# A change to a kernel

A Trainium2 kernel in Tile. Each change is traced through the code before it is run; then its result is given, and at the end why.

## The inputs

The reference program's inputs, by name, type and shape:

~~~text
x: float32 [2, 256, 56, 56]
L0_conv_w_g: float32 [8, 16, 256]
L0_conv_b_g: float32 [8, 16]
L0_conv_w_theta: float32 [8, 16, 256]
L0_conv_b_theta: float32 [8, 16]
L0_conv_w_phi: float32 [8, 16, 256]
L0_conv_b_phi: float32 [8, 16]
L0_conv_w_out: float32 [256, 128]
L0_conv_b_out: float32 [256]
L0_conv_gamma: float32 [256]
L0_conv_beta: float32 [256]
L0_conv_running_mean: float32 [256]
L0_conv_running_var: float32 [256]
L1_attn_W_attn: float32 [256, 768]
L1_attn_W_proj: float32 [256, 256]
L1_ffn_gate_w: float32 [256, 8]
L1_ffn_gate_b: float32 [8]
L1_ffn_W1: float32 [8, 256, 512]
L1_ffn_b1: float32 [8, 512]
L1_ffn_W2: float32 [8, 512, 256]
L1_ffn_b2: float32 [8, 256]
~~~

## The kernel

This version passes the check below. Parts that the changes do not touch are left out, as marked.

~~~python
from collections import deque
from contextlib import ExitStack
from functools import partial
import concourse.bass as bass
import concourse.tile as tile
from concourse import mybir
from concourse.masks import make_identity
from concourse._compat import with_exitstack
F32 = mybir.dt.float32
U32 = mybir.dt.uint32
I32 = mybir.dt.int32
AF = mybir.ActivationFunctionType
ALU = mybir.AluOpType
AX = mybir.AxisListType
PSUM = bass.MemoryType.PSUM
PE = mybir.EngineType.PE
# ... lines 17 to 43 left out
):
    nc = tc.nc
    P = 128
    B, C, N = x.shape
    NH = C // P
    CI = w_out.shape[0]
    G = 8
    HEADS = 4
    HS = C // HEADS
# ... lines 53 to 55 left out
    NCH = -(-N // P)
    W = 448
    NB = N // W
    QB = 512
    STARTS = list(range(0, N, QB))
    if N - STARTS[-1] < 2 * P and len(STARTS) > 1:
        STARTS[-1] -= P
    SEGS = list(zip(STARTS, STARTS[1:] + [N]))
    NS = len(SEGS)
    TOKEN, SLOT, MEAN, RSTD = range(C + E, C + E + 4)
    XW = C + E + 4
    LH = E // HEADS
# ... lines 68 to 71 left out
    MIXED = MOST0 + E
    NBLK = (2 * B * N + E * (P - 1)) // P
    GB = 3
    EARLY = 2
# ... lines 76 to 88 left out
    def pairs(first=0, end=NCH):
# ... lines 90 to 94 left out
    const = ctx.enter_context(tc.tile_pool(name="const", bufs=1))
# ... lines 96 to 103 left out
    def rows(name):
# ... lines 105 to 111 left out
    xds = [
        nc.dram_tensor(f"x_slots{b}", (blocks * P, words), F32, kind="Internal").ap()
# ... lines 114 to 117 left out
    NSUM = B * NH * NB
    sum_d = nc.dram_tensor("sums", (NSUM, 2, W), F32, kind="Internal").ap()
# ... lines 120 to 130 left out
    with tc.tile_pool(name="c_w", bufs=1) as cw, tc.tile_pool(name="c_s", bufs=2) as cs, tc.tile_pool(
        name="c_big", bufs=5, space=PSUM
    ) as cbig, tc.tile_pool(name="c_acc", bufs=1, space=PSUM) as cacc:
        xr = [cw.tile([P, NCH, C + 2], F32, name=f"xr{b}") for b in range(B)]
        xs = [cw.tile([P, NH, N], F32, name=f"x{b}") for b in range(B)]
# ... lines 136 to 170 left out
        wat = const.tile([P, NH, 2 * C], F32, name="wat")
# ... lines 172 to 212 left out
        same = cw.tile([P, NH, C], F32, name="same")
# ... lines 214 to 224 left out
        def quarter(q):
            return slice(1 + q * Q, 1 + (q + 1) * Q)
# ... lines 227 to 324 left out
        def apply(b, meanwhile):
            wf, sh = folded[b]
            waiting = 0
            for n, m, k in pairs():
                cp = cbig.tile([P, 2, C], F32, tag="big", name=f"cp_{b}_{n}")
                for a in range(m):
                    for c in range(NH):
                        nc.tensor.matmul(
                            cp[:k, a, :],
                            xs[b][:, c, (n + a) * P : (n + a) * P + k],
# ... lines 335 to 350 left out
        first = fold(0, gram(0, iter(())))
        second = fold(1, gram(1, first))
        for _ in first:
            pass
        apply(0, second)
        for _ in second:
# ... lines 357 to 366 left out
    ones = ones_t[:, :P]
# ... lines 368 to 382 left out
    own = const.tile([P, 1], F32, name="own")
    nc.gpsimd.iota(
        own, pattern=[[0, 1]], base=0, channel_multiplier=1,
# ... lines 386 to 394 left out
    row = const.tile([E, 1], F32, name="row")
    nc.gpsimd.iota(
        row, pattern=[[0, 1]], base=0, channel_multiplier=1,
# ... lines 398 to 403 left out
    idxs = [const.tile([P, 2, NCH], U32, name=f"idx{b}") for b in range(B)]
# ... lines 405 to 412 left out
    sums = const.tile([P, NSUM, 2 * W // P], F32, name="sums")
    good = const.tile([1, 2], I32, name="good")
    fits = const.tile([P, 1], F32, name="fits")
    def empty_slots(b):
        nc.sync.dma_start(
            out=xds[b].rearrange("(n p) w -> p n w", p=P),
            in_=fill[:, : xds[b].shape[1]].unsqueeze(1).to_broadcast(
                [P, xds[b].shape[0] // P, xds[b].shape[1]]
            ),
        )
    def layer1(nm, general):
        with ExitStack() as whole:
# ... lines 425 to 427 left out
            pm = pool(whole, "m", bufs=2, space=PSUM)
            bg = pool(whole, "bg", bufs=2)
            g1 = pool(whole, "g1", bufs=1)
            ring, score_banks = [], []
            def bank(name, shape=(P, 512)):
                turn = ring[0] % 4 if ring else 0
                if turn > 1:
                    ring[0] += 1
                    flat = score_banks[0].tile([P, 2, 512], F32, tag="sc", name=f"{name}_{nm}")[:, 0]
                    if shape[2:]:
                        return flat[:, : shape[1] * shape[2]].rearrange("p (a w) -> p a w", a=shape[1])
                    return flat[:, : shape[1]]
# ... lines 440 to 445 stand in the diff
                for c in range(NH):
                    nc.tensor.matmul(gpc, ones, gw[:, c], start=(c == 0), stop=(c == NH - 1))
                for c in range(NH):
                    nc.vector.scalar_tensor_tensor(gwc[:, c], gpc, -1.0 / C, gw[:, c], ALU.mult, ALU.add)
                    nc.vector.tensor_copy(
                        wv[:, c, :, HS:], gwc[:, c].rearrange("p (h e) -> p h e", h=HEADS)
                    )
            def turn_gate(place):
# ... lines 454 to 460 left out
                nc.scalar.copy(wT, tp)
                return wT
            def fold_gate(place, wT):
# ... lines 464 to 470 left out
                nc.scalar.copy(wpr[:, :, C:], wg)
            def project_qkv(b, qT, kT, v, px):
                def tiles(s):
                    return s[0] // P, -(-s[1] // P)
                todo = deque(p for s in SEGS for p in pairs(*tiles(s)))
# ... lines 476 to 488 left out
                def transpose(s, n, m, k):
# ... lines 490 to 501 left out
                    o, wp = n * P - SEGS[s][0], (m - 1) * P + k
                    nc.scalar.copy(px[:, s % 2, :, o : o + wp], tp[:, :, :wp])
                def query_key(s, which, hp):
                    first, end = SEGS[s]
                    w = end - first
                    ps = bank(f"qk_{b}_{s}_{which}_{hp}")
                    d0 = which * C + hp * P
                    for c in range(NH):
                        nc.tensor.matmul(
                            ps[:, :w],
                            wat[:, c, d0 : d0 + P],
                            px[:, s % 2, c, :w],
                            start=(c == 0),
                            stop=(c == NH - 1),
# ... lines 516 to 521 stand in the diff
                    o = n * P - SEGS[s][0]
                    for c in range(NH):
                        nc.tensor.matmul(
                            ps[:k, : C + E],
                            px[:, s % 2, c, o : o + k],
                            wv[:, c].rearrange("p h d -> p (h d)"),
                            start=(c == 0),
                            stop=(c == NH - 1),
                        )
                    half = (C + E) // NH
                    for hp in range(NH):
                        nc.scalar.copy(
                            v[hp][:k, n].rearrange("p a d -> p (a d)"),
                            ps[:k, hp * half : (hp + 1) * half],
                        )
                    first, end = tiles(SEGS[s])
                    if n + 1 < end:
                        return
                    full = [n for n in range(first, end) if chunk(n) == P]
                    for f, e, k in ((first, first + len(full), P), (first + len(full), end, chunk(end - 1))):
                        for hp in range(NH if f < e else 0):
                            c0 = C + 2 * hp * LH
                            nc.vector.tensor_tensor(
                                ts[b][:k, f:e, c0 : c0 + 2 * LH].rearrange("p n (a e) -> p n a e", a=2),
                                v[hp][:k, f:e, :, HS:],
                                ts[b][:k, f:e, SLOT : SLOT + 1].unsqueeze(3).to_broadcast(
                                    [k, e - f, 2, LH]
                                ),
                                ALU.mult,
                            )
                    read[b] = end == NCH
                def xs(s):
                    return [partial(transpose, s, *p) for p in pairs(*tiles(SEGS[s]))] if s < NS else []
                def qks(s):
# ... lines 556 to 562 stand in the diff
                for first, m, k in (*pairs(0, ready), *pairs(ready)):
                    while done() < (first + m - 1) * P + k:
                        yield False
                    yield "pe"
                    for n in range(first, first + m):
                        o = n * P
                        ps = bank(f"pp_{b}_{n}")
                        for c in range(NH):
                            nc.tensor.matmul(
                                ps[:k, : C + E], qT[:, c, o : o + k], wpr[:, c, :],
# ... lines 573 to 575 left out
                        nc.vector.tensor_tensor(t, t, ps[:k, : C + E], ALU.add)
                        if b == 0:
                            nc.sync.dma_start(out=rest_d[:k, n], in_=t[:, :C])
                    if b == 0:
                        queue.appendleft(closer(b, first, m, k))
                    else:
                        queue.insert(len(queue) - 1, closer(b, first, m, k))
# ... lines 583 to 585 left out
            unclosed = [NCH] * B
            spare = [0.0]
            def closer(b, first, m, k):
                for n in range(first, first + m):
                    stats(b, n, 1, k, bg, f"o{nm}{b}")
                    spare[0] -= 0.25
                    unclosed[b] -= 1
                    yield True
            def attend(qT, kT, v, fst, fs, psc, py, open_batch, visit, between, clock, later, finished):
                steps = []
                for b, i in ((b, i) for b in range(B) for i in range(NB)):
# ... lines 597 to 608 left out
                    for hp in range(NH):
                        if (b, i, hp) == (B - 1, NB - 1, NH - 1):
# ... lines 611 to 614 left out
                sts, accs, yps, single, summed = {}, {}, {}, {}, set()
                turns = [fst.tile([P, NH, 2, HS], F32, tag=f"turn{k}", bufs=1, name=f"turn{k}_{nm}") for k in range(2)]
                keep10 = fst.tile([P, P], F32, tag="keep", bufs=1, name=f"keep10_{nm}")
                for r in (0, HS):
                    nc.sync.dma_start(out=keep10[r : r + HS], in_=keep01[HS - r : 2 * HS - r])
                zeros = fill[:, : HS // 2].bitcast(mybir.dt.bfloat16)
                busy = {(r, c): 0 for r in range(2) for c in range(2)}
                def turned(i, j):
                    off = j * P - i * W
                    return 0 if i < 2 else {(0, P): 1, (0, 3 * P): 2, (1, 3 * HS): 1}.get((i % 2, off), 0)
                def halves(i, j):
                    off = j * P - i * W
                    return [
                        (half, (half + (turned(i, j) > 0)) % 2, max(0, off + half * HS if off >= 0 else 0))
                        for half in range(2)
                        if half * HS < chunk(j) and off + half * HS < W
                    ]
                def in_turn(products):
                    done = []
                    while products:
                        p = min(products, key=lambda p: (busy[p[:2]], p[2]))
                        products.remove(p)
# ... lines 637 to 641 left out
                        busy[q] = 0
                def turn_rows(b, i):
                    for j in range(NCH):
                        if j * P < (i + 1) * W and turned(i, j):
                            to = turns[turned(i, j) - 1]
                            for half, at, _ in halves(i, j):
                                for hp in range(NH):
                                    nc.sync.dma_start(
                                        out=to[at * HS : (at + 1) * HS, hp],
                                        in_=v[hp][half * HS : (half + 1) * HS, j, :, :HS],
                                    )
                def scores(n):
                    b, i, hp, j, first, last, order = steps[n]
                    q0 = i * W
                    off = j * P - q0
                    c0, c1 = max(0, off), min(W, off + P)
                    sn = f"{nm}{b}_{hp}_{i}_{j}"
                    ps = psc.tile([P, 2, 512], F32, tag="sc", name=f"sc_{sn}")
                    parts = halves(i, j)
                    products = []
                    for half, to, first_col in parts:
                        for a in range(2):
                            rows, dst = slice(a * HS, (a + 1) * HS), slice(to * HS, (to + 1) * HS)
                            keys = kT[hp][rows, j * P + half * HS : j * P + (half + 1) * HS]
                            if first_col > c0:
                                products.append(
                                    (a, to, (first_col - c0) // 4, (
                                        ps[dst, a, c0:first_col], zeros[rows], zeros[rows],
                                    ))
                                )
                            products.append(
                                (a, to, W - first_col, (
                                    ps[dst, a, first_col:W], keys, qT[rows, hp, q0 + first_col : q0 + W],
                                ))
                            )
                    for to, left, right in in_turn(products):
                        nc.tensor.matmul(to, left, right, start=True, stop=True)
                    st = fst.tile([P, 2, W], F32, tag="st", name=f"st_{sn}")
                    rows = slice(min(p[1] for p in parts) * HS, (max(p[1] for p in parts) + 1) * HS)
                    k = rows.stop - rows.start
                    nc.scalar.activation(st[rows, :, c0:], ps[rows, :, c0:W], AF.Exp, scale=SCALE)
                    if off > -P:
                        keep = keep10 if turned(i, j) else keep01
                        nc.vector.tensor_tensor(
                            st[rows, :, c0:c1],
                            st[rows, :, c0:c1],
                            keep[rows, c0 - off : c1 - off].unsqueeze(1).to_broadcast([k, 2, c1 - c0]),
                            ALU.mult,
                        )
                    if first:
                        single[b, hp, i] = st
                    elif (b, hp, i) in single:
                        one = single.pop((b, hp, i))
                        acc = accs[b, hp, i] = fs.tile([P, 2, W], F32, tag="acc", name=f"acc_{sn}")
                        nc.vector.tensor_tensor(acc[:, :, c0:], one[:, :, c0:], st[:, :, c0:], ALU.add)
                        if c0:
                            nc.vector.tensor_copy(acc[:, :, :c0], one[:, :, :c0])
                    else:
                        acc = accs[b, hp, i]
                        nc.vector.tensor_tensor(
                            acc[rows, :, c0:], acc[rows, :, c0:], st[rows, :, c0:], ALU.add
                        )
                    sts[n] = st
                def values(n):
                    b, i, hp, j, first, last, order = steps[n]
                    c0 = max(0, j * P - i * W)
                    sn = f"{nm}{b}_{hp}_{i}"
                    st = sts.pop(n)
                    if first:
                        yps[b, hp, i] = py.tile([P, 2, 512], F32, tag="y", name=f"yp_{sn}")
                    yp = yps[b, hp, i]
                    later_rows = {p[1] for o in order[order.index(j) + 1 :] for p in halves(i, o)}
                    products = []
                    for half, at, first_col in halves(i, j):
                        first_col = c0 if first else first_col
                        rows = slice(at * HS, (at + 1) * HS)
                        for a in range(2):
                            of = turns[turned(i, j) - 1][rows, hp, a] if turned(i, j) else v[hp][rows, j, a, :HS]
                            products.append(
                                (at, a, W - first_col, (
                                    yp[a * HS : (a + 1) * HS, at, first_col:W],
                                    of, st[rows, a, first_col:], at not in later_rows,
                                ))
                            )
                    for to, left, right, end in in_turn(products):
                        nc.tensor.matmul(to, left, right, start=first, stop=end)
                    if last:
                        yh = qT[:, hp, i * W : (i + 1) * W]
                        both = accs[b, hp, i]
                        if (b, hp, i) not in summed:
                            both = fst.tile([P, 2, W], F32, tag="st", name=f"both_{sn}")
                        nc.scalar.copy(both, yp[:, :, :W])
                        nc.gpsimd.tensor_tensor(yh, both[:, 0], both[:, 1], ALU.add)
                        del yps[b, hp, i]
                def sum_rows(b, hp, i):
                    acc = accs[b, hp, i]
                    summed.add((b, hp, i))
                    sp = bank(f"sp_{b}_{hp}_{i}")
                    flat = acc.rearrange("p a w -> p (a w)")
                    for g in range(4):
                        nc.tensor.matmul(
                            sp[g * 32 : (g + 1) * 32, : W // 2], ones[:, :32],
# ... lines 744 to 760 stand in the diff
                    later.append((clock[0] + 4, invert, b, hp, i, yh))
                def invert(b, hp, i, yh):
                    r = (b * NH + hp) * NB + i
                    sn = f"{nm}{b}_{hp}_{i}"
                    back = fs.tile([P, 2 * W // P], F32, tag="back", name=f"back_{sn}")
                    nc.vector.reciprocal(back, sums[:, r])
                    nc.sync.dma_start(
                        out=inv_d[r].rearrange("a (p f) -> (a p) f", p=HS), in_=back
                    )
                    rb = fs.tile([P, W], F32, tag="rb", bufs=3, name=f"rb_{sn}")
                    for a in range(2):
# ... lines 772 to 778 stand in the diff
                    later.append((clock[0] + 2, hand_on, b, hp, i, yh))
                def hand_on(b, hp, i, yh):
                    finished[b][hp] = (i + 1) * W
                def due(now):
                    while later and (now is None or later[0][0] <= now):
                        _, task, b, hp, i, yh = later.pop(0)
                        task(b, hp, i, yh)
                        later.sort(key=lambda e: e[0])
                def room(n):
                    _, i, _, j, first, _, _ = steps[n]
                    off = j * P - i * W
                    width = W - max(0, off)
                    return (
                        2 * 0.75 * width / W
                        - (0.42 if off > -P else 0)
                        - (0 if first else 0.07 + 1.02 * width / W)
                    )
                ends = {s[:2]: n for n, s in enumerate(steps)}
                LAG, BEHIND, FREED = 3, 2, 4
                visits = {BEHIND: (0, -1, NH - 1)}
                for n, s in enumerate(steps):
                    if s[5]:
                        change = s[0] + 1 < B and s[1:3] == (NB - 1, 0)
                        visits[n + 1 + (FREED + LAG if change else BEHIND)] = s[:3]
# ... lines 803 to 814 stand in the diff
                    if n < len(steps):
                        b, i = steps[n][:2]
                        if n == 0 or steps[n - 1][0] != b:
                            open_batch(b)
                        between(b, i, ends[b, i] - n, (steps[n][3] + 1) * P > i * W + 1, room(n))
                    late = n >= LAG and steps[n - LAG][4]
                    if n >= LAG:
                        due(clock[0])
# ... lines 823 to 830 stand in the diff
                        values(n - LAG)
                sum_rows(final[0], final[2], final[1])()
                return due
            def attend_general(b, qT, kT, v):
                QW = 112
                NQ = N // QW
                QP = QW // 2
                GRP = 8
                with ExitStack() as inner:
                    sst = pool(inner, f"s_st{b}", bufs=2)
                    ss = pool(inner, f"s_s{b}", bufs=2)
                    psc = pool(inner, f"s_sc{b}", bufs=1, space=PSUM)
                    py = pool(inner, f"s_y{b}", bufs=1, space=PSUM)
                    px = pool(inner, f"s_m{b}", bufs=3, space=PSUM)
# ... lines 845 to 850 left out
                    for hp in range(NH):
                        nc.gpsimd.memset(v[hp][:, :, :, HS : HS + 1], 1.0)
                    def spread(ps, col, pw, n, parts=P):
                        for t in range(n):
                            nc.tensor.matmul(
                                ps[:parts, t * pw : (t + 1) * pw],
# ... lines 857 to 861 left out
                    def scores(h, i):
                        hp, r0 = h // 2, HS * (h % 2)
                        q0 = i * QW
                        nk = -(-(q0 + QW) // P)
                        full = max(0, (q0 - P) // P + 1) if q0 >= P else 0
                        sn = f"{b}_{h}_{i}"
                        st = sst.tile([P, NCH, QW], F32, tag="st", name=f"gst_{sn}")
                        rm = ss.tile([P, QW], F32, tag="rm", name=f"rm_{sn}")
                        nc.gpsimd.memset(rm, LOWEST)
                        q = qT[r0 : r0 + HS, hp, q0 : q0 + QW]
                        def product(dst, j, c0):
                            k = chunk(j)
                            nc.tensor.matmul(
                                dst[:k],
                                kT[hp][r0 : r0 + HS, j * P : j * P + k],
                                q[:, c0:],
                                start=True,
                                stop=True,
                            )
                        for j0 in range(0, full, 2):
                            m = min(2, full - j0)
                            ps = psc.tile([P, 512], F32, tag="sc", name=f"gsc_{sn}_{j0}")
                            for jj in range(m):
                                product(ps[:, jj * QW : (jj + 1) * QW], j0 + jj, 0)
                            nc.scalar.copy(
                                st[:, j0 : j0 + m, :].rearrange("p a q -> p (a q)"), ps[:, : m * QW]
                            )
                            for jj in range(m):
                                nc.vector.tensor_tensor(rm, rm, st[:, j0 + jj, :], ALU.max)
                        for j in range(full, nk):
                            k = chunk(j)
                            off = j * P - q0
                            c0, c1 = max(0, off), min(QW, off + P)
                            ps = psc.tile([P, 512], F32, tag="sc", name=f"gsc_{sn}_{j}")
                            product(ps[:, c0:QW], j, c0)
                            nc.vector.tensor_tensor(
                                st[:k, j, c0:c1], ps[:k, c0:c1], tri[:k, c0 - off : c1 - off], ALU.add
                            )
                            if c1 < QW:
                                nc.vector.tensor_copy(st[:k, j, c1:], ps[:k, c1:QW])
                            nc.vector.tensor_tensor(
                                rm[:k, c0:], rm[:k, c0:], st[:k, j, c0:], ALU.max
                            )
                        return h, i, full, nk, st, rm
                    def exponentials(state):
                        h, i, full, nk, st, rm = state
                        sn = f"{b}_{h}_{i}"
                        tp = px.tile([P, 512], F32, tag="m", name=f"gtp_{sn}")
# ... lines 910 to 913 left out
                        mx = ss.tile([P, 2], F32, tag="mx", name=f"mx_{sn}")
# ... lines 915 to 920 left out
                        mb = px.tile([P, 512], F32, tag="m", name=f"mb_{sn}")
                        spread(mb, mx, QP, 2)
                        for j0 in range(0, full, GRP):
# ... lines 924 to 928 left out
                            nc.scalar.activation(part, part, AF.Exp, scale=SCALE)
                        for j in range(full, nk):
                            c0 = max(0, j * P - i * QW)
                            part = st[: chunk(j), j, c0:]
                            nc.vector.tensor_tensor(part, part, mb[: chunk(j), c0:QW], ALU.subtract)
                            nc.scalar.activation(part, part, AF.Exp, scale=SCALE)
                    def values(state):
                        h, i, full, nk, st, rm = state
                        hp, r0 = h // 2, HS * (h % 2)
                        sn = f"{b}_{h}_{i}"
                        yp = py.tile([P, 512], F32, tag="y", name=f"gyp_{sn}")
                        for j in range(nk):
                            c0 = max(0, j * P - i * QW)
                            k = chunk(j)
                            nc.tensor.matmul(
                                yp[: HS + 1, c0:QW],
                                v[hp][:k, j, h % 2, : HS + 1],
                                st[:k, j, c0:],
# ... lines 947 to 949 left out
                        ys = ss.tile([P, QW], F32, tag="ys", name=f"gys_{sn}")
                        nc.scalar.copy(ys[: HS + 1], yp[: HS + 1, :QW])
                        sp = px.tile([P, 512], F32, tag="m", name=f"gsp_{sn}")
                        for a in range(2):
                            nc.tensor.transpose(
                                sp[:QP, a : a + 1],
                                ys[HS : HS + 1, a * QP : (a + 1) * QP],
                                ident[HS : HS + 1, HS : HS + 1],
# ... lines 958 to 960 left out
                        rb = px.tile([P, 512], F32, tag="m", name=f"gyrb_{sn}")
# ... lines 962 to 985 left out
            def choose(b, f, e, step):
# ... lines 987 to 993 left out
                shape = [P, e - f, E]
# ... lines 995 to 1075 left out
            def dispatch(b):
# ... lines 1077 to 1137 left out
                first = few("first")
# ... lines 1139 to 1142 left out
                slot = g1.tile([P, NCH, E], F32, tag="both", name=f"slot_{nm}{b}")
# ... lines 1144 to 1210 left out
                def first_blocks():
# ... lines 1212 to 1223 left out
                    step = g1.tile([P, MIXED], F32, tag="step", name=f"step_{nm}{b}")
# ... lines 1225 to 1230 left out
                def last_blocks():
# ... lines 1232 to 1294 left out
                    step = g1.tile([P, MIXED - FULL0], F32, tag="step", name=f"step_{nm}{b}")
# ... lines 1296 to 1358 left out
            def experts(w1s, w2s, b2s, ex, es, ps6, between, need, written, settle, decide):
# ... lines 1360 to 1408 left out
                        to = ex.tile([P, GB], U32, tag="to", bufs=4, name=f"to_{nm}_{g}")
# ... lines 1410 to 1416 left out
                def inputs(n, group):
# ... lines 1418 to 1421 left out
                    rows = xb[g] if n < EARLY * GB else xb[:, g, :C]
# ... lines 1423 to 1600 left out
            def finish(b, oy, bufs):
                t = ts[b]
                def fetch(n, m, k):
# ... lines 1604 to 1608 left out
                    rows = res[:k, :m]
# ... lines 1610 to 1643 left out
                def add(n, m, k, ys, rows):
                    to = ys[0][:k] if b else rows
                    for a in range(m):
                        for c, y in enumerate(ys):
                            nc.vector.scalar_tensor_tensor(
                                to[:, a], y[:k, a], wts[b][:k, n + a, c : c + 1],
                                to[:, a] if c else rows[:, a], ALU.mult, ALU.add,
                            )
                        yield True
                def store(n, m, k, ys, rows, via=nc.sync):
# ... lines 1654 to 1657 left out
                    rows = ys[0][:k] if b else rows
# ... lines 1659 to 1711 left out
            def judge():
                while not ranked[B - 1]:
# ... lines 1714 to 1725 left out
                nc.tensor.matmul(gdp[:1, :1], tiles[:, 2:3], ones[:, 0:1], start=True, stop=True)
# ... lines 1727 to 1738 left out
            def pull(n=1, every=False):
                while n > 0:
                    for g in list(queue):
                        if g in held and not every:
                            continue
# ... lines 1744 to 1751 left out
            def products():
                for b, g in enumerate(batches):
                    if projected[b]:
                        continue
                    r = "pe" if g in held else advance(g)
                    while r is True and not projected[b]:
                        r = advance(g)
                    if r == "pe":
                        advance(g)
                        return
            projected, placed, ranked, sent = ([False] * B for _ in range(4))
            side, worked, scattered = deque(), [0], []
            gathered, stored, turn = [0], [0], [0]
            first, early_rows, scatter_rows, judged = [], [], [], []
            last_pool, hots = [], []
            def tokens(b, qT, done):
                yield from project_out(b, qT, done)
                projected[b] = True
                yield from dispatch(b)
                if b == 0:
                    w1s = room(f"w1s_{nm}").rearrange("p (c e h) -> p c e h", c=NH, e=E)
                    first.append(w1s)
# ... lines 1774 to 1778 left out
                    while not read[B - 1]:
# ... lines 1780 to 1792 left out
            for b in range(B):
# ... lines 1794 to 1801 left out
            end = whole.enter_context(ExitStack())
            spread_rows = whole.enter_context(ExitStack())
            px = pool(early_w, "px", bufs=1).tile([P, 2, NH, QB], F32, name=f"px_{nm}")
            kT, v = [], []
            for hp, stack in enumerate((early_w, att)):
                aw = pool(stack, f"aw{hp}", bufs=1)
                kT.append(aw.tile([P, N], F32, name=f"kT{hp}_{nm}"))
                v.append(aw.tile([P, NCH, HEADS // NH, HS + LH], F32, name=f"v{hp}_{nm}"))
            w2s, b2s, loads = [], [], deque()
            v0 = v[0].rearrange("p n a d -> p (n a d)")
            for k, place in enumerate((px.rearrange("p s c q -> p (s c q)"), kT[0], v0)):
# ... lines 1813 to 1816 left out
            for c, place in enumerate((kT[0], v0)):
                t = place[:, E * C : E * (C + P)].rearrange("p (e d) -> p e d", e=E)
                b2s.append(t)
                for e in range(E):
                    loads.append((True, t[:, e], b2[e, c * P : (c + 1) * P].partition_broadcast(P)))
            def load_w2(last):
                while loads and (last or not loads[0][0]):
                    _, t, w = loads.popleft()
                    nc.sync.dma_start(out=t, in_=w)
                    yield True
            aq = pool(end, "aq", bufs=1, side="right")
            qT = aq.tile([P, NH, N], F32, name=f"qT_{nm}")
            due = None
            if general:
# ... lines 1831 to 1837 stand in the diff
                    if b:
                        queue.append(choose_early(b))
                    queue.append(tokens(b, qT, lambda: N))
                    while not projected[b]:
                        pull(every=True)
            else:
                fst = pool(att, "fst", bufs=5)
                fs = pool(end, "fs", bufs=2, side="right")
                psc = pool(att, "psc", bufs=2, space=PSUM)
                score_banks.append(psc)
                py = pool(att, "py", bufs=1, space=PSUM)
                projections = [project_qkv(b, qT, kT, v, px) for b in range(B)]
# ... lines 1850 to 1871 stand in the diff
                    return psc.tile([P, 2, 512], F32, tag="sc", name=f"{name}_{nm}").rearrange(
                        "p a w -> p (a w)"
                    )[:, : shape[1] * (shape[2] if shape[2:] else 1)].rearrange(
                        "p (a w) -> p a w", a=shape[1] if shape[2:] else 1
                    )
                centre_gate(lambda *a: place(*a)[:, 0])
                wT = turn_gate(place)
                nc.scalar.activation(warm, eps5[:1], AF.Exp)
                keys = qks(0)
                for piece in keys[:2]:
                    piece()
                fold_gate(place, wT)
                for piece in keys[2:]:
                    piece()
                def open_batch(b):
                    batches.append(tokens(b, qT, lambda: min(finished[b])))
                    if b:
# ... lines 1889 to 1894 stand in the diff
                        assert ranked[0]
                        early_ids.extend(experts_of(0))
                    if last and hp + 1 == NH:
                        nc.scalar.activation(warm, eps5[:1], AF.Gelu)
                        while len(early_rows) < 2:
                            pull(every=True)
                        now = [partial(early_input, n, qT) for n in range(2)]
# ... lines 1902 to 1912 stand in the diff
                        pull()
                def between(b, i, left, cut, room):
                    if b == B - 1 and i == NB - 1 and left < NH * NCH - 2:
                        now = load_w2(left < NCH - 4)
                        for _ in range(1 if left > NCH - 4 else 2):
# ... lines 1918 to 1925 stand in the diff
                )
            att.close()
            def closing():
                if not general:
                    while finished[B - 1][NH - 1] < N:
                        until = turn[0] + (3 if later[0][0] - clock[0] > 2 else 1)
                        while turn[0] < until:
                            yield False
                        clock[0] = max(clock[0], later[0][0])
                        due(clock[0])
                    while not projected[B - 1]:
                        yield False
                    queue.append(judge())
                end.close()
# ... lines 1940 to 1942 left out
            with ExitStack() as moe:
# ... lines 1944 to 1959 left out
                def need(b):
                    while not sent[b]:
# ... lines 1962 to 1977 left out
                def meanwhile():
                    gathered[0] = stored[0] = 0
                    turn[0] += 1
                    if placed[1] and not sent[1]:
                        pull(2 + turn[0] % 2, every=True)
                    else:
                        pull(
                            4 if worked[0] >= MIXED or projected[1] and not sent[1] or not chosen[0] else 2, every=True
# ... lines 1986 to 1996 left out
                with tc.manual_schedule(engines={PE, DVE, POOL, SP, ACT}):
                    experts(
                        first[0], w2s, b2s, ex, es, ps6,
                        meanwhile, need, written, settle, decide,
                    )
    def late():
        b = B - 1
# ... lines 2004 to 2006 left out
        ) as lp:
            for n in range(DIRECT, NBLK):
# ... lines 2009 to 2027 left out
                b2e = lt.tile([P, C], F32, tag="b2", name=f"b2_{n}")
                nc.sync.dma_start(
                    out=b2e, in_=b2[bass.ds(e, 1)].rearrange("o d -> (o d)").partition_broadcast(P)
# ... lines 2031 to 2036 left out
                to = lt.tile([P, 1], U32, tag="to", name=f"to_{n}")
# ... lines 2038 to 2044 left out
                nc.scalar.copy(xT, tp)
# ... lines 2046 to 2117 left out
def kernel(**inputs):
# ... lines 2119 to 2122 left out
    B, C, HH, WW = a["x"].shape
# ... lines 2124 to 2150 left out
    for name, value in given.items():
        value = np.ascontiguousarray(value)
        arrays[f"in_{name}_dram"] = value
        args.append(
            nc.dram_tensor(
# ... lines 2156 to 2158 left out
    args.append(nc.dram_tensor("out_0_dram", (B, C, HH * WW), F32, kind="ExternalOutput").ap())
# ... lines 2160 to 2163 left out
~~~

## The check

Each version is built for the chip and then run in the instruction-level simulator with its race detector on. The run must end, and the outputs must be finite and agree with the reference within bounds. A version can fail by a data race, a semaphore race, a deadlock, NaN or inf, wrong values, a read of memory that it has not written, or a refusal by the build. The simulator fills memory that was never written with NaN and refuses most reads of bytes that still belong to an earlier tile. Tile gives a tile its slot at its first write; tiles of one tag take their slots in the order in which the code first writes them, while other ready work may be reordered; a deadlock over slots is found when the kernel is built.

## Change 1, to the kernel above

~~~diff
--- before.py
+++ after.py
@@ -440,6 +440,11 @@
                 if ring:
                     ring[0] += 1
                 return pm.tile(list(shape), F32, tag="m", name=f"{name}_{nm}")
+            def two_banks(name, own):
+                if own:
+                    return [pm.tile([P, 512], F32, tag="m", name=f"{name}{x}_{nm}") for x in range(2)]
+                ps = score_banks[0].tile([P, 2, 512], F32, tag="sc", name=f"{name}_{nm}")
+                return [ps[:, 0], ps[:, 1]]
             def centre_gate(place):
                 gp = place("gp", (P, 512))
                 gpc = gp[:, :E]
@@ -516,6 +521,27 @@
                         )
                     to = kT[hp] if which else qT[:, hp]
                     nc.scalar.copy(to[:, first:end], ps[:, :w])
+                def quarters(s):
+                    first, end = SEGS[s]
+                    w = end - first
+                    for turn in range(2 * NH):
+                        which, hp = turn % 2, turn // 2
+                        d0 = which * C + hp * P
+                        halves = two_banks(f"qk4_{b}_{s}_{which}_{hp}", turn + 1 == 2 * NH)
+                        for c in range(NH):
+                            for r in range(2):
+                                rows = slice(r * HS, (r + 1) * HS)
+                                for o in range(0, P, HS):
+                                    nc.tensor.matmul(
+                                        halves[r][o : o + HS, :w],
+                                        wat[rows, c, d0 + o : d0 + o + HS],
+                                        px[rows, s % 2, c, :w],
+                                        start=(c == 0),
+                                        stop=(c == NH - 1),
+                                    )
+                        to = (kT[hp] if which else qT[:, hp])[:, first:end]
+                        nc.scalar.copy(to, halves[0][:, :w])
+                        nc.vector.tensor_tensor(to, to, halves[1][:, :w], ALU.add)
                 def value(s, n):
                     k = chunk(n)
                     ps = bank(f"v_{b}_{n}", (P, 512))
@@ -556,7 +582,7 @@
                     return [partial(query_key, s, which, hp) for which in range(2) for hp in range(NH)]
                 def vs(s):
                     return [partial(value, s, n) for n in range(*tiles(SEGS[s]))]
-                return xs, qks, vs
+                return xs, qks, vs, quarters
             read = [False] * B
             def project_out(b, qT, done):
                 ready = (NB - 1) * W // P if b else NCH
@@ -744,17 +770,30 @@
                             flat[:, g * W // 2 : (g + 1) * W // 2], start=True, stop=True,
                         )
                     return partial(store_sums, b, hp, i, sp)
+                def sum_quarters(b, hp, i):
+                    acc = accs[b, hp, i]
+                    sp = two_banks(f"sp_{b}_{hp}_{i}", hp > 0)
+                    for r in range(2):
+                        rows = slice(r * HS, (r + 1) * HS)
+                        for a in range(2):
+                            nc.tensor.matmul(
+                                sp[r][a * HS : (a + 1) * HS, :W], ones[rows, :HS], acc[rows, a],
+                                start=True, stop=True,
+                            )
+                    line = fs.tile([P, W], F32, tag="rb", bufs=3, name=f"line_{nm}{b}_{hp}_{i}")
+                    nc.scalar.copy(line, sp[0][:, :W])
+                    nc.vector.tensor_tensor(line, line, sp[1][:, :W], ALU.add)
+                    follow(b, hp, i, line, HS)
                 def store_sums(b, hp, i, sp):
+                    line = fs.tile([P, W], F32, tag="rb", bufs=3, name=f"line_{nm}{b}_{hp}_{i}")
+                    nc.scalar.copy(line[:, : W // 2], sp[:, : W // 2])
+                    follow(b, hp, i, line[:, : W // 2], 32)
+                def follow(b, hp, i, line, step):
                     yh = qT[:, hp, i * W : (i + 1) * W]
                     r = (b * NH + hp) * NB + i
-                    sn = f"{nm}{b}_{hp}_{i}"
-                    line = fs.tile([P, W], F32, tag="rb", bufs=3, name=f"line_{sn}")
-                    nc.scalar.copy(line[:, : W // 2], sp[:, : W // 2])
-                    split = sum_d[r].rearrange("a (h w) -> (a h) w", h=2)
-                    for g in range(4):
-                        nc.sync.dma_start(
-                            out=split[g : g + 1], in_=line[g * 32 : g * 32 + 1, : W // 2]
-                        )
+                    split = sum_d[r].rearrange("a (h w) -> (a h) w", w=line.shape[1])
+                    for g in range(split.shape[0]):
+                        nc.sync.dma_start(out=split[g : g + 1], in_=line[g * step : g * step + 1])
                     nc.sync.dma_start(
                         out=sums[:, r], in_=sum_d[r].rearrange("a (p f) -> (a p) f", p=HS)
                     )
@@ -772,7 +811,8 @@
                         nc.sync.dma_start(
                             out=rb[a * HS : (a + 1) * HS], in_=inv_d[r, a].partition_broadcast(HS)
                         )
-                    later.append((clock[0] + 6, partial(scale, rb), b, hp, i, yh))
+                    loading = b == B - 1 and i == NB - 1
+                    later.append((clock[0] + (9 if loading else 6), partial(scale, rb), b, hp, i, yh))
                 def scale(rb, b, hp, i, yh):
                     nc.vector.tensor_tensor(yh, yh, rb, ALU.mult)
                     spare[0] -= 0.6
@@ -803,12 +843,8 @@
                 final = visits.pop(len(steps) + BEHIND)
                 visits[len(steps) + 1] = final
                 for n in range(len(steps) + LAG):
-                    copy_sums = None
                     if n in visits:
                         visit(*visits[n])
-                        b, i, hp = visits[n]
-                        if i >= 0 and visits[n] != final:
-                            copy_sums = sum_rows(b, hp, i)
                         aligned()
                     if n + 1 < len(steps) and n > LAG and steps[n][2] == 0 and steps[n - LAG - 1][2] == 0 and steps[n - LAG - 1][4]:
                         turn_rows(*steps[n][:2])
@@ -823,8 +859,8 @@
                         clock[0] += 1
                     if n >= LAG and not late:
                         values(n - LAG)
-                    if copy_sums:
-                        copy_sums()
+                    if n in visits and visits[n][1] >= 0 and visits[n] != final:
+                        sum_quarters(visits[n][0], visits[n][2], visits[n][1])
                     if n < len(steps):
                         scores(n)
                     if late:
@@ -1831,7 +1867,7 @@
                 centre_gate(bank)
                 fold_gate(bank, turn_gate(bank))
                 for b in range(B):
-                    xs, qks, vs = project_qkv(b, qT, kT, v, px)
+                    xs, qks, vs, _ = project_qkv(b, qT, kT, v, px)
                     for piece in xs(0) + [p for s in range(NS) for p in qks(s) + vs(s) + xs(s + 1)]:
                         piece()
                     attend_general(b, qT, kT, v)
@@ -1850,22 +1886,20 @@
                 finished = [[0] * NH for b in range(B)]
                 clock, later, tick = [0], [], [0]
                 def ahead(b, i, hp):
-                    xs, qks, vs = projections[b]
+                    xs, _, vs, _ = projections[b]
                     if i < 0:
                         return vs(0), xs(1)
                     if i + 1 < NS:
-                        if hp == 0:
-                            return qks(i + 1), xs(i + 2)[:1]
                         after = projections[b + 1][0](0) if i + 2 == NS and b + 1 < B else []
-                        return vs(i + 1), xs(i + 2)[1:] + after
+                        return vs(i + 1), xs(i + 2) + after
                     if b + 1 == B:
                         return [], []
-                    xs, qks, vs = projections[b + 1]
+                    xs, qks, vs, _ = projections[b + 1]
                     if hp == 0:
                         return qks(0) + vs(0), xs(1)[:1]
                     return [], xs(1)[1:]
                 att.enter_context(tc.manual_schedule(engines={PE, DVE, POOL, SP, ACT}))
-                xs, qks, vs = projections[0]
+                xs, qks, vs, _ = projections[0]
                 for piece in xs(0):
                     piece()
                 def place(name, shape):
@@ -1889,6 +1923,12 @@
                         queue.append(choose_early(b))
                     queue.append(batches[b])
                 def visit(b, i, hp):
+                    if hp == 0 and 0 <= i and i + 1 < NS:
+                        projections[b][3](i + 1)
+                        if i + 2 == NS:
+                            for _ in range(2):
+                                products()
+                        return make_room()
                     now, then = ahead(b, i, hp)
                     last = b + 1 == B and i + 1 == NB
                     if last and hp == 0:
@@ -1902,11 +1942,13 @@
                     ring.append(0)
                     for piece in now:
                         piece()
-                    for _ in range(2):
+                    for _ in range(4 if hp and 0 <= i < NS - 2 else 2):
                         products()
                     for piece in then:
                         piece()
                     ring.clear()
+                    make_room()
+                def make_room():
                     spare[0] = min(spare[0] + 2.0, 2.0)
                     while spare[0] > 0.3:
                         spare[0] -= 0.8 if placed[0] and not sent[0] else 0.5
@@ -1918,8 +1960,9 @@
                             next(now, None)
                     tick[0] += 1
                     spare[0] = min(spare[0], 1.0) + room
-                    if spare[0] > -0.8:
-                        spare[0] -= 0.35
+                    sending = placed[0] and not sent[0]
+                    if spare[0] > (-0.9 if sending else -0.8):
+                        spare[0] -= 0.3 if sending else 0.35
                         pull()
                 due = attend(
                     qT, kT, v, fst, fs, psc, py, open_batch, visit, between, clock, later, finished
~~~

### Trace

1. Hunks in order.
- `two_banks`: two "m" tiles of `pm` (bufs=2) if `own`, else both banks of one "sc" tile of `psc` (bufs=2).
- `quarters(s)`: q/k projection of a segment as 64x64 array tiles into two banks, then ScalarE copy and VectorE add into `kT`/`qT`.
- `project_qkv` returns four values.
- `sum_quarters`, `follow`: column sums of `acc` in two banks, a "rb" tile `line`, DMAs to `sum_d`.
- `invert`: delay 9 for the last block.
- Main loop: `sum_rows` with `copy_sums` replaced by `sum_quarters` after `values`.
- General path, `ahead`, `xs, qks, vs, _`: unpacking; at hp 0 `qks(i+1)` and `xs(i+2)[:1]` are dropped.
- `visit`: `quarters(i+1)` at hp 0; new `products()` counts; `make_room`.
- `between`: pacing constants.

2. Shapes. `keys[:2]`, `h // 2` and HS rows in halves of P fit C=256, NH=2, HS=64. W=448. N is left out; with N=3136, NB=7 and STARTS end at 3072, moved to 2944, so NS=7 and w is at most 512.

3. `quarters` operands. r=1: `wat[64:128, c, ...]` and `px[64:128, ...]` both start at partition 64; the output starts at o=0 or 64. Each row tile r has its own bank, `halves[r]`, so two row tiles never write one bank. Both forms of `two_banks` give separate 2 KiB banks.

4. Accumulation in `quarters`. In bank r two groups are open, o=0 (quadrants 0,1) and o=64 (quadrants 2,3), both with `start=(c == 0)`. Does the second start clear the first's bits? The Trainium skill, "PSUM — Partial Sum Buffer", gives the zero region as bank times written quadrants, and calls groups in different quadrants independent. The c=1 matmuls therefore add. The sum of both halves covers all 256 channels, as `query_key` did. The add has one PSUM input. turn 0..3 gives (q,0),(k,0),(q,1),(k,1), all four.

5. Slots. Turns 0 to 2 take "sc"; each is written, copied and added before the next is traced, and `scores` evacuates its `ps` inside the same call. Turn 3 takes both "m" slots, both read within the turn. An "m" tile left with later-traced readers would deadlock this. `project_out` reads `ps` before its next yield, and `copy_sums`, which held `sp` across `between`, is gone. Yields inside `dispatch` are left out.

6. Timing of `quarters(i+1)`. The old `ahead` returned `qks(i+1)` as `now` at the same visit (b,i,0), so `qT` and `kT` columns are written at the same place. Its input `px[:, (i+1)%2]`: `xs(1)` at visit i=-1; `xs(i+2)` whole at visit (i,1), after `vs(i+1)`. It overwrites the slot of segment i, whose `quarters` ran at (i-1,0) and `vs` at (i-1,1). `quarters(i+2)` reads it at (i+1,0), after. For i=5, `xs(7)` is empty and `after` puts segment 0 of the next batch in slot 0, while `vs(6)` reads slot 0 first as `now`; unchanged order. For batch 1, `xs(1)[:1]` and `[1:]` come at visits (0,6,0),(0,6,1), before `quarters(1)` at (1,0,0). The dropped `xs(i+2)[:1]` is recovered by the unsliced list.

7. `sum_quarters` arithmetic. `sp[r][a*64:(a+1)*64, :448]` is the sum over rows r of `acc[:, a]`, 448 fp32 within a bank, each start and stop. The add gives head a's sum on partitions a*64 on. `follow` with width 448: h=1, `split` has 2 rows, read from `line[0]` and `line[64]`. For the final block, width 224, h=2, 4 rows at step 32, as before. Every partition of `line` is written.

8. The removed call to `sum_rows` also did `summed.add((b, hp, i))`; `sum_quarters` does not. In `values` at `last`: `both = accs[...]`, replaced by a fresh "st" tile if not summed. Does the copy `nc.scalar.copy(both, yp[:, :, :W])` overwrite `acc` before the sums are read? With not summed it writes the fresh tile, so `acc` stays intact.

9. Order by numbers. Last step s; visit at n = s+1+2 = s+3; `values(n - LAG)` = `values(s)` at the same n. Before: `sum_rows` ran first, marked summed, and `both` reused `acc`. Now `values(s)` runs first, then `sum_quarters`; so every block takes a fresh "st" tile. This path existed already for `change` (visit at s+8) and for the final block.

10. Does the extra "st" tile fit in `fst` bufs=5? At n=s+3, before `scores(n)`: live are st of s+1 and s+2, awaiting `values`; st(s) is consumed by the matmuls just traced. `both` makes a fourth at most, read by the GpSimd add at once. st(s+1) is `first`, held in `single` until `scores(s+2)`, already traced. `scores(s+3)` then takes a slot. At n=s+4 `late` holds: `scores(s+4)` precedes `values(s+1)`, so s+1..s+4 are live, 4, with `both` released by an earlier-traced add. Five slots suffice without waiting on later work.

11. "acc" slots, `fs` bufs=2. acc of the block ending at s is read at n=s+3; the next acc is written at `scores(s+2)` in the other slot; the third comes a whole block later. For `change`, the sum is at s+8, the same n as before, now after `values` but before `scores(n)`, as the old `sum_rows` was. `sum_quarters` at hp 0 takes an "sc" tile before `scores(n)`, evacuated in-call; at hp 1 both "m" slots.

12. "rb" slots, bufs=3. `line` is released by DMAs traced at once. `rb` is held until `scale`. With delay 9 for (1,6,0): its `rb` is scaled before the final `line` is written, the final `line` is transient, then the final `rb`; block (1,5,1) was scaled a block earlier. Three slots hold, and a waiting write would wait only on earlier-traced readers. `later` is sorted after each task, and `closing` drains it until `finished[B-1][NH-1]` reaches N; hp 0 is queued earlier with the same delays and so hands on first.

13. Pacing. More `products()` calls only advance `project_out`, gated by `done()`. The early return skips `ring.append(0)`, so `bank` uses `pm` only. `assert ranked[0]` at the last block and the `while` loops depend on counts in left-out lines; the pacing is no slower on its face, since `between` pulls more often while sending.

14. Weighing. No certain fault follows from the printed lines. The riskiest new access is the read of `acc` by `sum_quarters` after `values`, closed by `if (b, hp, i) not in summed`. The residual risks are the double "m" allocation beside unseen generators (deadlock) and the pacing assert. The forecast is a pass.

Verdict before the run: it passes the check (chance of passing: 77 in 100).

### Result

The version passed the check.

## Why change 1 passed

A near version failed with a data race:

~~~text
PsumBankConflict: PSUM bank conflict (core 0): PE WRITE(qka_0_1_f_1098) and the earlier PE WRITE(qka_0_1_f_1098) both use PSUM bank 5, partitions 0-31, and nothing orders them: the earlier instruction is PE instruction #436 and engine PE is only synchronized with PE instructions through #433. PSUM collision: two Tensor Engine matmuls from different row tiles (stationary operands at SBUF partitions 64 and 0, tiling mode 64x64) write the same PSUM bank quadrant (partitions 0-63 and 0-63) without ordering. The PE array runs different row tiles of one tiling mode concurrently; on trn2 this is NRT error 1004 (PSUM_COLLISION) at 4 or more fp32 columns per matmul and silently wrong sums at 1-2 colu [cut]
~~~

From that version to this one (the hunks that bear on the fault; 5 others are left out):

~~~diff
--- before.py
+++ after.py
@@ -441,4 +441,9 @@
                     ring[0] += 1
                 return pm.tile(list(shape), F32, tag="m", name=f"{name}_{nm}")
+            def two_banks(name, own):
+                if own:
+                    return [pm.tile([P, 512], F32, tag="m", name=f"{name}{x}_{nm}") for x in range(2)]
+                ps = score_banks[0].tile([P, 2, 512], F32, tag="sc", name=f"{name}_{nm}")
+                return [ps[:, 0], ps[:, 1]]
             def centre_gate(place):
                 gp = place("gp", (P, 512))
@@ -517,48 +522,25 @@
                     to = kT[hp] if which else qT[:, hp]
                     nc.scalar.copy(to[:, first:end], ps[:, :w])
-                def quarters(s, amid):
+                def quarters(s):
                     first, end = SEGS[s]
-                    h = (end - first) // 2
-                    kinds = {"a": (0, 0), "b": (1, 0), "c": (0, 1), "d": (1, 1)}
-                    banks = {}
-                    def begin(job):
-                        name = f"qk{job}_{b}_{s}_{nm}"
-                        if job == "d":
-                            banks[job] = [pm.tile([P, 512], F32, tag="m", name=f"{name}{x}") for x in range(2)]
-                        else:
-                            ps = score_banks[0].tile([P, 2, 512], F32, tag="sc", name=name)
-                            banks[job] = [ps[:, 0], ps[:, 1], ps]
-                    def slot(job, n):
-                        which, hp = kinds[job]
+                    w = end - first
+                    for turn in range(2 * NH):
+                        which, hp = turn % 2, turn // 2
                         d0 = which * C + hp * P
-                        c = n // 2
-                        for r in range(2):
-                            x = 1 - r if n in (1, 2) else r
-                            rows = slice(r * HS, (r + 1) * HS)
-                            for o in range(0, P, HS):
-                                nc.tensor.matmul(
-                                    banks[job][x][o : o + HS, :h],
-                                    wat[rows, c, d0 + o : d0 + o + HS],
-                                    px[rows, s % 2, c, x * h : (x + 1) * h],
-                                    start=n == 0, stop=n == 3,
-                                )
-                    def leave(job):
-                        which, hp = kinds[job]
+                        halves = two_banks(f"qk4_{b}_{s}_{which}_{hp}", turn + 1 == 2 * NH)
+                        for c in range(NH):
+                            for r in range(2):
+                                rows = slice(r * HS, (r + 1) * HS)
+                                for o in range(0, P, HS):
+                                    nc.tensor.matmul(
+                                        halves[r][o : o + HS, :w],
+                                        wat[rows, c, d0 + o : d0 + o + HS],
+                                        px[rows, s % 2, c, :w],
+                                        start=(c == 0),
+                                        stop=(c == NH - 1),
+                                    )
                         to = (kT[hp] if which else qT[:, hp])[:, first:end]
-                        if job == "d":
-                            for x in range(2):
-                                nc.scalar.copy(to[:, x * h : (x + 1) * h], banks[job][x][:, :h])
-                        else:
-                            nc.scalar.copy(to.rearrange("p (x w) -> p x w", x=2), banks[job][2][:, :, :h])
-                    for turn in "a0 b0 a1 a2 b1 b2 a3 d0 b3 c0 d1 c1 c2 d2 c3 - d3".split():
-                        if turn == "-":
-                            amid()
-                            continue
-                        job, n = turn[0], int(turn[1])
-                        if n == 0:
-                            begin(job)
-                        slot(job, n)
-                        if n == 3:
-                            leave(job)
+                        nc.scalar.copy(to, halves[0][:, :w])
+                        nc.vector.tensor_tensor(to, to, halves[1][:, :w], ALU.add)
                 def value(s, n):
                     k = chunk(n)
@@ -791,24 +771,18 @@
                         )
                     return partial(store_sums, b, hp, i, sp)
-                def begin_sums(b, hp, i):
-                    sn = f"{nm}{b}_{hp}_{i}"
-                    acc, h = accs[b, hp, i], W // 2
-                    sp = psc.tile([P, 2, 512], F32, tag="sc", name=f"sp_{sn}")
-                    def quarter(n):
-                        for r in range(2):
-                            rows, x = slice(r * HS, (r + 1) * HS), r ^ n
-                            for a in range(2):
-                                nc.tensor.matmul(
-                                    sp[a * HS : (a + 1) * HS, x, :h], ones[rows, :HS],
-                                    acc[rows, a, x * h : (x + 1) * h], start=n == 0, stop=n == 1,
-                                )
-                    quarter(0)
-                    def end_sums():
-                        quarter(1)
-                        summed.add((b, hp, i))
-                        line = fs.tile([P, W], F32, tag="rb", bufs=3, name=f"line_{sn}")
-                        nc.scalar.copy(line.rearrange("p (x w) -> p x w", x=2), sp[:, :, :h])
-                        follow(b, hp, i, line, HS)
-                    return end_sums
+                def sum_quarters(b, hp, i):
+                    acc = accs[b, hp, i]
+                    sp = two_banks(f"sp_{b}_{hp}_{i}", hp > 0)
+                    for r in range(2):
+                        rows = slice(r * HS, (r + 1) * HS)
+                        for a in range(2):
+                            nc.tensor.matmul(
+                                sp[r][a * HS : (a + 1) * HS, :W], ones[rows, :HS], acc[rows, a],
+                                start=True, stop=True,
+                            )
+                    line = fs.tile([P, W], F32, tag="rb", bufs=3, name=f"line_{nm}{b}_{hp}_{i}")
+                    nc.scalar.copy(line, sp[0][:, :W])
+                    nc.vector.tensor_tensor(line, line, sp[1][:, :W], ALU.add)
+                    follow(b, hp, i, line, HS)
                 def store_sums(b, hp, i, sp):
                     line = fs.tile([P, W], F32, tag="rb", bufs=3, name=f"line_{nm}{b}_{hp}_{i}")
~~~

The easiest place to break is the 64x64 tiling in `quarters`. Row tiles r=0 and r=1 (stationary operands at SBUF partitions 0 and 64) both write output partitions `o : o + HS`. The Trainium skill, "PSUM — Partial Sum Buffer", states that different row tiles may not write one bank at the same time and that software must order them. The message states the same rule.

The line that holds is `halves[r][o : o + HS, :w]`: the bank follows r for every c, so a bank of one tile only ever sees one row tile. The contraction halves meet outside the PE, in `nc.vector.tensor_tensor(to, to, halves[1][:, :w], ALU.add)`. `sum_quarters` does likewise with `sp[r]`.

The near version chose the bank by `x = 1 - r if n in (1, 2) else r`, so each bank accumulated from both row tiles. In bank x=1, slot a0 writes from r=1 and slot a1 from r=0, with only b0's four matmuls between. The message names tile `qka_0_1_f_1098`, bank 5, partitions 0-63, operands at 64 and 0, which is likely that a0/a1 pair at o=0. Its `begin_sums` swapped banks too (`r ^ n`); the run stopped earlier, so that fault is not run. The pass comes from the simulator; the chip was not run.

The trace in hindsight. The forecast was right. Step 3 decided it: "Each row tile r has its own bank". Step 14 ranked the `acc` read riskiest; the near run points at the bank choice.

Step 9 holds: "This path existed already for `change` (visit at s+8) and for the final block". The final visit is at `len(steps) + 1`, `values(last)` at `len(steps) + 2`, and `sum_rows` follows the loop, so the final block took the fresh tile, as did `change`. Step 13 is false where it says "More `products()` calls": with NS=7 the two visits of a block still make four calls in all, and for i from 0 to 4 the two at hp 0 only move to hp 1 (`range(4 if hp and 0 <= i < NS - 2 else 2)`).

Step 2 assumed N=3136. Steps 5 and 13 rested on left-out `dispatch` yields and pacing counts; the pass settles both: no slot deadlock, and `assert ranked[0]` held.

To carry over. When matmuls of one tiling mode are split into row tiles (stationary operands starting at different SBUF partitions) that write the same output partitions, with no wait or explicit drain between them, check that the PSUM bank index follows the row tile on every trip of the accumulation, and that partial sums of different row tiles are added outside the PE. A few matmuls issued in between do not order the two writes.
